# Raw-Bass fused pre-LN decoder layer: RoPE self-attention, latent cross-attention and FP8 gated FFN, with hand-written semaphores across five engines

A Trainium2 kernel in raw Bass, reviewed for correctness before it was run.

## The reference

~~~python
import numpy as np
import jax
import jax.numpy as jnp
def _softmax(x, axis=-1):
    return jax.nn.softmax(x, axis=axis)
def _gelu(x):
    return jax.nn.gelu(x, approximate=True)
def _silu(x):
    return jax.nn.silu(x)
def _sigmoid(x):
    return jax.nn.sigmoid(x)
def _layernorm(x, axis=-1, eps=1e-05):
    m = jnp.mean(x, axis=axis, keepdims=True)
    v = jnp.var(x, axis=axis, keepdims=True)
    return (x - m) / jnp.sqrt(v + eps)
def _scatter_add(tgt, idx, src, axis=0):
    return tgt.at[idx].add(src)
def _segment_sum(src, seg, n):
    return jax.ops.segment_sum(src, seg, n)
kernel_name = 'mk_decoder_preln_d1_seqx_r4_855813'
def setup_inputs(seed: int=0):
    np.random.seed(seed)
    _w = jnp.asarray
    def _rec_inputs():
        import jax
        import jax.numpy as jnp
        _rk = jax.random.key(seed)
        x = 7.22e-05 + 1 * jax.random.normal(jax.random.fold_in(_rk, 1), (8, 112, 512), jnp.float32)
        _lenS = 112 - jax.random.randint(jax.random.fold_in(_rk, 7), (8,), 0, max(1, 112 // 4) + 1, jnp.int32)
        _lenS2 = 375 - jax.random.randint(jax.random.fold_in(_rk, 8), (8,), 0, max(1, 375 // 4) + 1, jnp.int32)
        _ctx_512P = jax.random.normal(jax.random.fold_in(_rk, 11), (8, 16, 128), jnp.float32)
        _ctx_512c = jax.random.dirichlet(jax.random.fold_in(_rk, 511), 0.3 * jnp.ones((16,), jnp.float32), (8, 375))
        _ctx_512t = jnp.einsum('bsk,bkd->bsd', _ctx_512c, _ctx_512P)
        _ctx_512t = _ctx_512t * jax.lax.rsqrt(jnp.mean(jnp.square(_ctx_512t)) + 1e-12) * 0.953939
        ctx_512 = -0.000514642 + 1.00011 * (_ctx_512t + 0.3 * jax.random.normal(jax.random.fold_in(_rk, 611), (8, 375, 128), jnp.float32))
        return (x, ctx_512)
    x, ctx_512 = _rec_inputs()
    def _L0_attn_setup():
        import jax, jax.numpy as jnp
        import numpy as np
        N_HEADS = 16
        def _rope_tables(seq_len, head_dim, dtype=jnp.float32):
            pos = jnp.arange(seq_len, dtype=jnp.float32)[:, None]
            exps = -jnp.arange(0, head_dim, 2, dtype=jnp.float32) / head_dim
            thetas = jnp.repeat(jnp.power(10000.0, exps), 2)
            angles = pos * thetas[None, :]
            return (jnp.cos(angles).astype(dtype), jnp.sin(angles).astype(dtype))
        def _apply_rope(x, cos, sin):
            x_even = x[..., 0::2]
            x_odd = x[..., 1::2]
            x_rot = jnp.stack((-x_odd, x_even), axis=-1).reshape(x.shape)
            return x * cos[None, :, None, :] + x_rot * sin[None, :, None, :]
        key = jax.random.key(seed)
        ks = jax.random.split(key, 5)
        B, S, E = (2, 512, 512)
        scale = 1.0 / np.sqrt(E)
        return {'x': jax.random.normal(ks[0], (B, S, E), dtype=jnp.float32), 'Wq': jax.random.normal(ks[1], (E, E), dtype=jnp.float32) * scale, 'bq': jnp.zeros((E,), dtype=jnp.float32), 'Wk': jax.random.normal(ks[2], (E, E), dtype=jnp.float32) * scale, 'bk': jnp.zeros((E,), dtype=jnp.float32), 'Wv': jax.random.normal(ks[3], (E, E), dtype=jnp.float32) * scale, 'bv': jnp.zeros((E,), dtype=jnp.float32), 'Wo': jax.random.normal(ks[4], (E, E), dtype=jnp.float32) * scale, 'bo': jnp.zeros((E,), dtype=jnp.float32)}
    _L0_attn_all = _L0_attn_setup()
    _L0_attn_in = {k: v for k, v in _L0_attn_all.items() if k in ('Wq', 'bq', 'Wk', 'bk', 'Wv', 'bv', 'Wo', 'bo')}
    del _L0_attn_all
    def _L0_xattn_setup():
        import jax, jax.numpy as jnp
        import numpy as np
        B, S, H, NH, L = (2, 512, 512, 16, 128)
        HD = H // NH
        key = jax.random.key(seed)
        k1, k2, k3, k4, k5 = jax.random.split(key, 5)
        scale = 0.02
        return {'q': jax.random.normal(k1, (B, S, H), dtype=jnp.float32), 'latent_kv': jax.random.normal(k2, (B, S, L), dtype=jnp.float32), 'Wq': jax.random.normal(k3, (H, H), dtype=jnp.float32) * scale, 'Wkv_expand': jax.random.normal(k4, (2 * H, L), dtype=jnp.float32) * scale, 'Wout': jax.random.normal(k5, (H, H), dtype=jnp.float32) * scale}
    _L0_xattn_all = _L0_xattn_setup()
    _L0_xattn_in = {k: v for k, v in _L0_xattn_all.items() if k in ('Wq', 'Wkv_expand', 'Wout')}
    del _L0_xattn_all
    def _L0_ffn_setup():
        import jax, jax.numpy as jnp
        import numpy as np
        BF16 = jnp.bfloat16
        E4M3 = jnp.float8_e4m3fn
        FEATURES = 512
        HIDDEN = 2048
        B, S = (4, 512)
        def _qdot(x, w, out_dtype=BF16):
            return jnp.dot(x.astype(E4M3), w.astype(E4M3), preferred_element_type=out_dtype)
        key = jax.random.key(seed)
        k1, k2, k3 = jax.random.split(key, 3)
        x = jax.random.normal(k1, (B, S, FEATURES), dtype=BF16)
        w_gating = jax.random.normal(k2, (2, FEATURES, HIDDEN), dtype=jnp.float32) / np.sqrt(FEATURES)
        w_linear = jax.random.normal(k3, (HIDDEN, FEATURES), dtype=jnp.float32) / np.sqrt(HIDDEN)
        return {'x': x, 'w_gating': w_gating, 'w_linear': w_linear}
    _L0_ffn_all = _L0_ffn_setup()
    _L0_ffn_in = {k: v for k, v in _L0_ffn_all.items() if k in ('w_gating', 'w_linear')}
    del _L0_ffn_all
    return {'x': x, 'ctx_512': ctx_512, 'L0_attn_Wq': _L0_attn_in['Wq'], 'L0_attn_bq': _L0_attn_in['bq'], 'L0_attn_Wk': _L0_attn_in['Wk'], 'L0_attn_bk': _L0_attn_in['bk'], 'L0_attn_Wv': _L0_attn_in['Wv'], 'L0_attn_bv': _L0_attn_in['bv'], 'L0_attn_Wo': _L0_attn_in['Wo'], 'L0_attn_bo': _L0_attn_in['bo'], 'L0_xattn_Wq': _L0_xattn_in['Wq'], 'L0_xattn_Wkv_expand': _L0_xattn_in['Wkv_expand'], 'L0_xattn_Wout': _L0_xattn_in['Wout'], 'L0_ffn_w_gating': _L0_ffn_in['w_gating'], 'L0_ffn_w_linear': _L0_ffn_in['w_linear']}
def reference(x, ctx_512, L0_attn_Wq, L0_attn_bq, L0_attn_Wk, L0_attn_bk, L0_attn_Wv, L0_attn_bv, L0_attn_Wo, L0_attn_bo, L0_xattn_Wq, L0_xattn_Wkv_expand, L0_xattn_Wout, L0_ffn_w_gating, L0_ffn_w_linear):
    import jax
    import jax.numpy as jnp
    def _L0_attn_ref(x, Wq, bq, Wk, bk, Wv, bv, Wo, bo):
        import jax, jax.numpy as jnp
        import numpy as np
        N_HEADS = 16
        def _rope_tables(seq_len, head_dim, dtype=jnp.float32):
            pos = jnp.arange(seq_len, dtype=jnp.float32)[:, None]
            exps = -jnp.arange(0, head_dim, 2, dtype=jnp.float32) / head_dim
            thetas = jnp.repeat(jnp.power(10000.0, exps), 2)
            angles = pos * thetas[None, :]
            return (jnp.cos(angles).astype(dtype), jnp.sin(angles).astype(dtype))
        def _apply_rope(x, cos, sin):
            x_even = x[..., 0::2]
            x_odd = x[..., 1::2]
            x_rot = jnp.stack((-x_odd, x_even), axis=-1).reshape(x.shape)
            return x * cos[None, :, None, :] + x_rot * sin[None, :, None, :]
        B, S, E = x.shape
        H = N_HEADS
        D = E // H
        cos, sin = _rope_tables(S, D, x.dtype)
        q = (x @ Wq + bq).reshape(B, S, H, D)
        k = (x @ Wk + bk).reshape(B, S, H, D)
        v = (x @ Wv + bv).reshape(B, S, H, D)
        q = _apply_rope(q, cos, sin)
        k = _apply_rope(k, cos, sin)
        scores = jnp.einsum('bshd,bthd->bhst', q, k) / jnp.sqrt(jnp.asarray(D, x.dtype))
        causal = jnp.triu(jnp.ones((S, S), dtype=bool), k=1)
        scores = jnp.where(causal[None, None], -jnp.inf, scores)
        attn = jax.nn.softmax(scores, axis=-1)
        out = jnp.einsum('bhst,bthd->bshd', attn, v).reshape(B, S, E)
        return out @ Wo + bo
    def _L0_xattn_ref(q, latent_kv, Wq, Wkv_expand, Wout):
        import jax, jax.numpy as jnp
        import numpy as np
        B, S, H, NH, L = (2, 512, 512, 16, 128)
        HD = H // NH
        b, sq, _ = q.shape
        sk = latent_kv.shape[1]
        qp = q @ Wq.T
        kv = latent_kv @ Wkv_expand.T
        k, v = jnp.split(kv, 2, axis=-1)
        qh = qp.reshape(b, sq, NH, HD).transpose(0, 2, 1, 3)
        kh = k.reshape(b, sk, NH, HD).transpose(0, 2, 1, 3)
        vh = v.reshape(b, sk, NH, HD).transpose(0, 2, 1, 3)
        inv_sqrt_d = 1.0 / jnp.sqrt(jnp.float32(HD))
        scores = jnp.einsum('bhqd,bhkd->bhqk', qh, kh) * inv_sqrt_d
        causal = jnp.tril(jnp.ones((sq, sk), dtype=bool))
        scores = jnp.where(causal, scores, jnp.finfo(scores.dtype).min)
        attn = jax.nn.softmax(scores, axis=-1)
        out = jnp.einsum('bhqk,bhkd->bhqd', attn, vh)
        out = out.transpose(0, 2, 1, 3).reshape(b, sq, H)
        return out @ Wout.T
    def _L0_ffn_ref(x, w_gating, w_linear):
        import jax, jax.numpy as jnp
        import numpy as np
        BF16 = jnp.bfloat16
        E4M3 = jnp.float8_e4m3fn
        FEATURES = 512
        HIDDEN = 2048
        B, S = (4, 512)
        def _qdot(x, w, out_dtype=BF16):
            return jnp.dot(x.astype(E4M3), w.astype(E4M3), preferred_element_type=out_dtype)
        ff_gate = _qdot(x, w_gating[0])
        gate_value = jax.nn.gelu(ff_gate)
        ff1 = _qdot(x, w_gating[1])
        activations = gate_value * ff1
        outputs = _qdot(activations, w_linear)
        return outputs
    x = x + _L0_attn_ref(_layernorm(x, axis=-1), L0_attn_Wq, L0_attn_bq, L0_attn_Wk, L0_attn_bk, L0_attn_Wv, L0_attn_bv, L0_attn_Wo, L0_attn_bo)
    x = x + _L0_xattn_ref(_layernorm(x, axis=-1), ctx_512, L0_xattn_Wq, L0_xattn_Wkv_expand, L0_xattn_Wout)
    x = x + _L0_ffn_ref(_layernorm(x, axis=-1), L0_ffn_w_gating, L0_ffn_w_linear)
    return x
_drawn_inputs = setup_inputs
def setup_inputs(seed=0):
    import zlib
    import numpy as np
    out = dict(_drawn_inputs(seed))
    spreads = {'L0_attn_bq': (0.0, 0.1),
     'L0_attn_bk': (0.0, 0.286),
     'L0_attn_bv': (0.0, 0.1),
     'L0_attn_bo': (0.0, 0.1)}
    factors = {'L0_xattn_Wq': 4.264}
    for name, (base, spread) in spreads.items():
        noise = np.random.default_rng([zlib.crc32(name.encode()), seed]).standard_normal(out[name].shape)
        drawn = base * np.exp(spread * noise) if base else spread * noise
        out[name] = jnp.asarray(drawn.astype(out[name].dtype))
    for name, factor in factors.items():
        out[name] = (out[name] * factor).astype(out[name].dtype)
    return out
~~~

## The kernel

A first version; none has passed the check yet.

The kernel runs a whole decoder layer on one core, keeping the residual, transposed activations, Q, K and V in SBUF. Projections use a float32r high/low split for near-fp32 accuracy, the FFN uses FP8 with the reference's bf16 roundings, and the causal mask is added by an identity matmul. Weights stream through three staging slots while attention runs as a software pipeline over TensorE, VectorE, ScalarE and GpSimd. Cross-attention loads only the first 112 context tokens, since the causal mask hides the rest.

~~~python
from contextlib import ExitStack
import numpy as np
import concourse.bass as bass
from concourse import mybir
F32 = mybir.dt.float32
F32R = mybir.dt.float32r
BF16 = mybir.dt.bfloat16
F8 = mybir.dt.float8e4
ALU = mybir.AluOpType
ACT = mybir.ActivationFunctionType
AX_X = mybir.AxisListType.X
P = 128
B, S, E = 8, 112, 512
H, D = 16, 32
L = 128
F = 2048
N = B * S
NT = N // P
HALF = N // 2
KT = E // P
FT = F // P
RG = P // D
UNITS = B * RG
EPS = 1e-5
MASKED = -1.0e38
STAGE = 1024
SLOTS = 3
T_LAG, PV_LAG = 3, 4
PIECES = ([("wqk", k) for k in range(KT)] + [("wv", i) for i in range(2)] + [("wo", i) for i in range(2)]
          + [("wxkv", 0), ("ctx", 0)] + [("wxq", i) for i in range(2)] + [("ffn", i) for i in range(8)]
          + [("wxo", i) for i in range(2)] + [("ffn", i) for i in range(8, 24)])
SPLIT = [n for n, p in enumerate(PIECES) if p[0] != "ffn"]
DVE_LO = [0, 2, 4]
POOL_PIECES = [n for n in range(len(PIECES)) if n not in DVE_LO]
def piece_number(name, i):
    return PIECES.index((name, i))
def decoder_layer(nc, x, ctxT, wqk, bqk, wv, bv, wo, bo, wxq, wxkv, wxo, wg, wl, ident_in, ident_in16, rope_in, mask_in, out):
    with ExitStack() as stack:
        def sb(name, shape, dt):
            return stack.enter_context(nc.sbuf_tensor(name, shape, dt))
        def sem(name):
            return stack.enter_context(nc.semaphore(name))
        def over(name, shape, dt, at):
            return nc.alloc_sbuf_tensor_at(name, shape, dt, offset=at)
        xres = sb("xres", [P, NT, E], F32)
        xT_hi = sb("xT_hi", [P, KT, N], F32R)
        xT_lo = sb("xT_lo", [P, KT, N], F32R)
        qT = sb("qT", [P, KT, N], F32)
        kT = sb("kT", [P, KT, N], F32)
        v_sb = sb("v_sb", [S, B, E], F32)
        act8 = qT[:].rearrange("p k n -> p (k n)").bitcast(F8)[:, 0:FT * N].rearrange("p (c n) -> p c n", c=FT)
        w1_at = nc.sbuf_base
        w1_hi = sb("w1_hi", [P, KT, 2 * E], F32R)
        w1_lo = sb("w1_lo", [P, KT, 2 * E], F32R)
        wg8 = over("wg8", [P, KT, 2 * F], F8, w1_at)
        wl8 = over("wl8", [P, FT, E], F8, w1_at + KT * 2 * F)
        x8T = over("x8T", [P, KT, N], F8, w1_at + KT * 2 * F + FT * E)
        w2_hi = sb("w2_hi", [P, KT, E], F32R)
        w2_lo = sb("w2_lo", [P, KT, E], F32R)
        w3_hi = sb("w3_hi", [P, KT, E], F32R)
        w3_lo = sb("w3_lo", [P, KT, E], F32R)
        wxkv_hi = sb("wxkv_hi", [P, 2 * E], F32R)
        wxkv_lo = sb("wxkv_lo", [P, 2 * E], F32R)
        ctx_hi = sb("ctx_hi", [P, N], F32R)
        ctx_lo = sb("ctx_lo", [P, N], F32R)
        stage = sb("stage", [P, SLOTS, STAGE], F32)
        xhat = sb("xhat", [P, 2, E], F32)
        probs = sb("probs", [P, 4, HALF], F32)
        probsT = sb("probsT", [P, 2, HALF], F32)
        stats = sb("stats", [P, 3 * NT, 6], F32)
        moments = sb("moments", [P, 3 * NT, 2], F32)
        rstd = sb("rstd", [P, 3 * NT], F32)
        minus_half = sb("minus_half", [P, 1], F32)
        negmax = sb("negmax", [P, 4, RG], F32)
        sums = sb("sums", [P, 4, RG], F32)
        rsums = sb("rsums", [P, 4, RG], F32)
        ident = sb("ident", [P, P], F32)
        ident16 = sb("ident16", [P, P], BF16)
        mask = sb("mask", [P, S], BF16)
        rope = sb("rope", [P, 4, S], F32)
        bqk_sb = sb("bqk_sb", [P, 2 * KT], F32)
        bv_sb = sb("bv_sb", [P, E], F32)
        bo_sb = sb("bo_sb", [P, E], F32)
        bank = [stack.enter_context(nc.psum_tensor(f"bank{i}", [P, 512], F32)) for i in range(8)]
        WIDE = [bank[i] for i in (0, 1, 2, 7)]
        TURN = [bank[3], bank[4]]
        SIDE = [bank[5], bank[6]]
        ROWS = [bank[0], bank[1]]
        XQK = [bank[2], bank[7]]
        x_in = [sem(f"x_in{t}") for t in range(NT)]
        const_in = sem("const_in")
        bias_in = sem("bias_in")
        stage_in = [sem(f"stage_in{i}") for i in range(SLOTS)]
        hi_ready = sem("hi_ready")
        dve_piece = sem("dve_piece")
        pool_piece = sem("pool_piece")
        ident16_ready = sem("ident16_ready")
        half_ready = sem("half_ready")
        stats_ready = sem("stats_ready")
        moments_ready = sem("moments_ready")
        var_eps_ready = sem("var_eps_ready")
        rstd_ready = sem("rstd_ready")
        xhat_ready = sem("xhat_ready")
        turned = sem("turned")
        xT_hi_ready = sem("xT_hi_ready")
        xT_lo_ready = sem("xT_lo_ready")
        qk_done = sem("qk_done")
        qk_biased = sem("qk_biased")
        qk_swapped = sem("qk_swapped")
        qk_sin = sem("qk_sin")
        qk_cos = sem("qk_cos")
        qk_ready = sem("qk_ready")
        v_done = sem("v_done")
        v_ready = sem("v_ready")
        bo_added = sem("bo_added")
        scores_done = sem("scores_done")
        negmax_ready = sem("negmax_ready")
        exp_ready = sem("exp_ready")
        rsum_ready = sem("rsum_ready")
        probs_ready = sem("probs_ready")
        probs_turned = sem("probs_turned")
        probsT_ready = sem("probsT_ready")
        pv_done = sem("pv_done")
        oT_hi_ready = sem("oT_hi_ready")
        oT_lo_ready = sem("oT_lo_ready")
        rows_done = sem("rows_done")
        resid_ready = sem("resid_ready")
        xqk_done = sem("xqk_done")
        xqk_ready = sem("xqk_ready")
        gate_done = sem("gate_done")
        up_done = sem("up_done")
        gate16_ready = sem("gate16_ready")
        gelu_ready = sem("gelu_ready")
        up16_ready = sem("up16_ready")
        prod_ready = sem("prod_ready")
        act8_ready = sem("act8_ready")
        down_done = sem("down_done")
        down16_ready = sem("down16_ready")
        out_ready = sem("out_ready")
        stored = sem("stored")
        gate16 = probs[:, 0:2, :].rearrange("p a n -> p (a n)").bitcast(BF16)[:, 0:4 * HALF].rearrange(
            "p (a n) -> p a n", a=4)
        up16 = probs[:, 2:4, :].rearrange("p a n -> p (a n)").bitcast(BF16)[:, 0:4 * HALF].rearrange(
            "p (a n) -> p a n", a=4)
        down16 = probsT[:].rearrange("p a n -> p (a n)").bitcast(BF16)[:, 0:2 * E].rearrange(
            "p (a n) -> p a n", a=2)
        block = stack.enter_context(nc.Block())
        def wait_piece(eng, name, i):
            n = piece_number(name, i)
            if n in DVE_LO:
                eng.wait_ge(dve_piece, DVE_LO.index(n) + 1)
            else:
                eng.wait_ge(pool_piece, POOL_PIECES.index(n) + 1)
        def wait_staged(eng, n):
            eng.wait_ge(stage_in[n % SLOTS], 16 * (n // SLOTS + 1))
        def piece_ap(n, part):
            name, i = PIECES[n]
            if name == "wqk":
                return (w1_hi, w1_lo)[part][:, i, :]
            if name in ("wv", "wxq"):
                return (w2_hi, w2_lo)[part][:, 2 * i:2 * i + 2, :]
            if name in ("wo", "wxo"):
                return (w3_hi, w3_lo)[part][:, 2 * i:2 * i + 2, :]
            if name == "wxkv":
                return (wxkv_hi, wxkv_lo)[part][:, :]
            return (ctx_hi, ctx_lo)[part][:, :]
        def staged(n, like=None):
            name = PIECES[n][0]
            width = N if name == "ctx" else STAGE
            raw = stage[:, n % SLOTS, 0:width]
            return raw.rearrange("p (k n) -> p k n", k=2) if name in ("wv", "wxq", "wo", "wxo") else raw
        def source(n):
            name, i = PIECES[n]
            if name == "wqk":
                return wqk[i * P:(i + 1) * P, :]
            if name in ("wv", "wo", "wxq", "wxo"):
                w = {"wv": wv, "wo": wo, "wxq": wxq, "wxo": wxo}[name]
                return w.rearrange("(k p) n -> p k n", p=P)[:, 2 * i:2 * i + 2, :]
            if name == "wxkv":
                return wxkv[:, :]
            if name == "ctx":
                return ctxT[:, :, 0:S]
            if i < 16:
                return wg[i // 4 * P:(i // 4 + 1) * P, i % 4 * STAGE:(i % 4 + 1) * STAGE]
            return wl.rearrange("(c p) n -> p c n", p=P)[:, 2 * (i - 16):2 * (i - 16) + 2, :]
        def staged_dst(n):
            name, i = PIECES[n]
            raw = stage[:, n % SLOTS, :]
            if name == "ctx":
                return raw[:, 0:N].rearrange("p (b s) -> p b s", b=B)
            if name in ("wv", "wxq", "wo", "wxo") or (name == "ffn" and i >= 16):
                return raw.rearrange("p (k n) -> p k n", k=2)
            return raw
        @block.sync
        def _(sp):
            for t in range(NT):
                sp.dma_start(xres[:, t, :], x[t * P:(t + 1) * P, :]).then_inc(x_in[t], 16)
                if t == 0:
                    sp.dma_start(ident[:], ident_in).then_inc(const_in, 16)
            for n in range(len(PIECES)):
                if n >= SLOTS:
                    wait_piece(sp, *PIECES[n - SLOTS])
                sp.dma_start(staged_dst(n), source(n)).then_inc(stage_in[n % SLOTS], 16)
            for t in range(NT):
                sp.wait_ge(out_ready, t + 1)
                sp.dma_start(out[t * P:(t + 1) * P, :], xhat[:, t % 2, :]).then_inc(stored, 16)
            sp.wait_ge(stored, 16 * NT)
        def hi_of(act, n):
            wait_staged(act, n)
            name = PIECES[n][0]
            if name == "wxq":
                act.wait_ge(v_done, B)
            if name == "wxo":
                act.wait_ge(rows_done, NT)
            nc.scalar.activation(piece_ap(n, 0), staged(n), ACT.Copy).then_inc(hi_ready, 1)
        def lo_of(eng, n):
            eng.wait_ge(hi_ready, SPLIT.index(n) + 1)
            engine, signal = (nc.vector, dve_piece) if n in DVE_LO else (nc.gpsimd, pool_piece)
            engine.tensor_tensor(piece_ap(n, 1), staged(n), piece_ap(n, 0).bitcast(F32),
                                 ALU.subtract).then_inc(signal, 1)
        @block.gpsimd
        def _(pool):
            nc.gpsimd.memset(minus_half[:], -0.5).then_inc(half_ready, 1)
            def rstd_of(first, count, at):
                cols = slice(first, first + count)
                pool.wait_ge(moments_ready, first + count)
                nc.gpsimd.tensor_scalar(rstd[:, cols], moments[:, cols, 1], EPS, None, ALU.add)\
                    .then_inc(var_eps_ready, 1)
                pool.wait_ge(var_eps_ready, at + 1)
                nc.gpsimd.tensor_tensor(rstd[:, cols], rstd[:, cols], minus_half[:].to_broadcast([P, count]),
                                        ALU.pow).then_inc(rstd_ready, 1)
            def cast8(n):
                i = PIECES[n][1]
                wait_staged(pool, n)
                if i == 0:
                    pool.wait_ge(qk_done, 2 * 2 * KT)
                if i < 16:
                    dst = wg8[:, i // 4, i % 4 * STAGE:(i % 4 + 1) * STAGE]
                    src = stage[:, n % SLOTS, :]
                else:
                    dst = wl8[:, 2 * (i - 16):2 * (i - 16) + 2, :]
                    src = stage[:, n % SLOTS, :].rearrange("p (k n) -> p k n", k=2)
                nc.gpsimd.tensor_copy(dst, src, saturate=True).then_inc(pool_piece, 1)
            pool.wait_ge(half_ready, 1)
            rstd_of(0, 2, 0)
            rstd_of(2, NT - 2, 1)
            for n in (1, 3, 5):
                lo_of(pool, n)
            pool.wait_ge(const_in, 16 * 5)
            for i in range(2 * 2 * KT):
                m = i % (2 * KT)
                pool.wait_ge(qk_biased, i + 1)
                if i >= 2:
                    pool.wait_ge(qk_ready, i - 1)
                cos = rope[:, 0 if m < KT else 2, :]
                nc.gpsimd.tensor_tensor(
                    probs[:, 2 + i % 2, :].rearrange("p (b s) -> p b s", b=B // 2),
                    probs[:, i % 2, :].rearrange("p (b s) -> p b s", b=B // 2),
                    cos.unsqueeze(1).to_broadcast([P, B // 2, S]), ALU.mult).then_inc(qk_cos, 1)
            pool.wait_ge(bias_in, 16 * 2)
            def attention(a):
                for u in range(UNITS):
                    g = UNITS * a + u
                    pool.wait_ge(rsum_ready, g + 1)
                    pr = probs[0:S, g % 4, :].rearrange("p (t k) -> p t k", t=RG)
                    nc.gpsimd.tensor_tensor(pr, pr, rsums[0:S, g % 4, :].unsqueeze(2).to_broadcast([S, RG, S]),
                                            ALU.mult).then_inc(probs_ready, 1)
                    if a == 0:
                        if u % 3 == 1 and u // 3 < NT:
                            t = u // 3
                            pool.wait_ge(xhat_ready, t + 1)
                            nc.gpsimd.tensor_tensor(xres[:, t, :], xres[:, t, :], bo_sb[:], ALU.add)\
                                .then_inc(bo_added, 1)
                        if u % 3 == 2 and u // 3 < 6:
                            lo_of(pool, 6 + u // 3)
                        if 20 <= u < 28:
                            cast8(12 + u - 20)
                    else:
                        if u in (2, 5):
                            lo_of(pool, 20 + u // 3)
                        if u >= 6 and u % 3 != 2 and 22 + (u - 6) // 3 * 2 + u % 3 < len(PIECES):
                            cast8(22 + (u - 6) // 3 * 2 + u % 3)
            attention(0)
            for t in range(NT):
                rstd_of(NT + t, 1, 2 + t)
            attention(1)
            for t in range(NT):
                rstd_of(2 * NT + t, 1, 2 + NT + t)
        @block.scalar
        def _(act):
            act.dma_start(ident16[:], ident_in16).then_inc(const_in, 16)
            act.dma_start(mask[0:S, :], mask_in).then_inc(const_in, 16)
            act.dma_start(rope[:], rope_in).then_inc(const_in, 16)
            act.dma_start(bqk_sb[:], bqk).then_inc(const_in, 16)
            act.dma_start(bv_sb[:], bv.rearrange("(a n) -> a n", a=1).to_broadcast([P, E])).then_inc(bias_in, 16)
            act.dma_start(bo_sb[:], bo.rearrange("(a n) -> a n", a=1).to_broadcast([P, E])).then_inc(bias_in, 16)
            def hi_of_tile(t):
                act.wait_ge(turned, t + 1)
                src = TURN[t % 2][:, :].rearrange("p (k n) -> p k n", k=KT)
                j = t % NT
                if t < 2 * NT:
                    nc.scalar.activation(xT_hi[:, :, j * P:(j + 1) * P], src, ACT.Copy).then_inc(xT_hi_ready, 1)
                else:
                    if j == 0:
                        act.wait_ge(qk_done, 2 * 2 * KT)
                    nc.scalar.activation(x8T[:, :, j * P:(j + 1) * P], src, ACT.Copy, saturate=True)\
                        .then_inc(xT_hi_ready, 1)
            for t in range(NT):
                if t < 6:
                    hi_of(act, t)
                hi_of_tile(t)
            act.wait_ge(const_in, 16 * 5)
            for i in range(2 * 2 * KT):
                act.wait_ge(qk_done, i + 1)
                if i >= 2:
                    act.wait_ge(qk_swapped, i - 1)
                    act.wait_ge(qk_cos, i - 1)
                m = i % (2 * KT)
                nc.scalar.activation(probs[:, i % 2, :], WIDE[i % 4][:, 0:HALF], ACT.Identity,
                                     bias=bqk_sb[:, m:m + 1]).then_inc(qk_biased, 1)
            act.wait_ge(qk_ready, 2 * 2 * KT)
            def attention(a):
                for s in range(UNITS + PV_LAG):
                    if s < UNITS:
                        g = UNITS * a + s
                        act.wait_ge(negmax_ready, g + 1)
                        if g >= 4:
                            act.wait_ge(probs_turned, g - 3)
                            act.wait_ge(rsum_ready, g - 3)
                        for t in range(RG):
                            last = nc.scalar.activation(
                                probs[0:S, g % 4, t * S:(t + 1) * S], WIDE[g % 4][0:S, t * S:(t + 1) * S], ACT.Exp,
                                bias=negmax[0:S, g % 4, t:t + 1], accum_out=sums[0:S, g % 4, t:t + 1])
                        last.then_inc(exp_ready, 1)
                        if a == 0 and s % 3 == 2 and s // 3 < 6:
                            hi_of(act, 6 + s // 3)
                        if a == 1 and s in (2, 5):
                            hi_of(act, 20 + s // 3)
                    u = s - PV_LAG
                    if u >= 0 and u % RG == RG - 1:
                        b = u // RG
                        act.wait_ge(pv_done, UNITS * a + u + 1)
                        nc.scalar.activation(xT_hi[:, :, b * S:(b + 1) * S],
                                             SIDE[b % 2][:, 0:HALF].rearrange("p (r q) -> p r q", r=RG),
                                             ACT.Copy).then_inc(oT_hi_ready, 1)
            attention(0)
            for t in range(NT):
                hi_of_tile(NT + t)
            for i in range(4 * KT):
                act.wait_ge(xqk_done, i + 1)
                m, h = i % KT, i // KT % 2
                dst = (kT if i < 2 * KT else qT)[:, m, h * HALF:(h + 1) * HALF]
                nc.scalar.activation(dst, XQK[i % 2][:, 0:HALF], ACT.Copy,
                                     scale=1.0 if i < 2 * KT else float(D) ** -0.5).then_inc(xqk_ready, 1)
            attention(1)
            for t in range(NT):
                hi_of_tile(2 * NT + t)
            for s in range(2 * FT + 1):
                if s < 2 * FT:
                    act.wait_ge(gate_done, s + 1)
                    if s >= 2:
                        act.wait_ge(gelu_ready, s - 1)
                    nc.scalar.activation(gate16[:, s % 2, :], ROWS[s % 2][:, 0:HALF], ACT.Copy)\
                        .then_inc(gate16_ready, 1)
                if s >= 1:
                    i = s - 1
                    act.wait_ge(gate16_ready, i + 1)
                    if i >= 2:
                        act.wait_ge(prod_ready, i - 1)
                    nc.scalar.activation(gate16[:, 2 + i % 2, :], gate16[:, i % 2, :], ACT.Gelu_apprx_tanh)\
                        .then_inc(gelu_ready, 1)
            for t in range(NT):
                act.wait_ge(down_done, t + 1)
                if t >= 2:
                    act.wait_ge(out_ready, t - 1)
                nc.scalar.activation(down16[:, t % 2, :], TURN[t % 2][:, :], ACT.Copy).then_inc(down16_ready, 1)
        @block.vector
        def _(dve):
            swap_halves = [(i + D // 2) % D for i in range(D)]
            def stats_of(t):
                j = t % NT
                nc.vector.bn_stats(stats[:, t, :], xres[:, j, :]).then_inc(stats_ready, 1)
                dve.wait_ge(stats_ready, t + 1)
                nc.vector.bn_aggr(moments[:, t, :], stats[:, t, :]).then_inc(moments_ready, 1)
            def normalise(t, rstd_count):
                dve.wait_ge(rstd_ready, rstd_count)
                if t >= 2:
                    dve.wait_ge(turned, t - 1)
                nc.vector.tensor_scalar(xhat[:, t % 2, :], xres[:, t % NT, :], moments[:, t, 0:1], rstd[:, t:t + 1],
                                        ALU.subtract, ALU.mult).then_inc(xhat_ready, 1)
            def lo_of_tile(t):
                dve.wait_ge(xT_hi_ready, t + 1)
                j = t % NT
                src = TURN[t % 2][:, :].rearrange("p (k n) -> p k n", k=KT)
                nc.vector.tensor_tensor(xT_lo[:, :, j * P:(j + 1) * P], src,
                                        xT_hi[:, :, j * P:(j + 1) * P].bitcast(F32),
                                        ALU.subtract).then_inc(xT_lo_ready, 1)
            for t in range(NT):
                dve.wait_ge(x_in[t], 16)
                stats_of(t)
            for t in range(NT + 1):
                if t < NT:
                    normalise(t, 1 if t < 2 else 2)
                if t >= 1:
                    lo_of_tile(t - 1)
                    if t - 1 < 6 and t - 1 in DVE_LO:
                        lo_of(dve, t - 1)
            dve.wait_ge(const_in, 16 * 5)
            dve.wait_ge(bias_in, 16 * 2)
            def v_out(i, biased):
                b = i % B
                dve.wait_ge(v_done, i + 1)
                if biased:
                    nc.vector.tensor_tensor(v_sb[:, b, :], SIDE[i % 2][0:S, :], bv_sb[0:S, :], ALU.add)\
                        .then_inc(v_ready, 1)
                else:
                    nc.vector.tensor_copy(v_sb[:, b, :], SIDE[i % 2][0:S, :]).then_inc(v_ready, 1)
            for h in range(2):
                for m in range(2 * KT):
                    i = h * 2 * KT + m
                    swapped = probsT[:, i % 2, :]
                    swapped3 = swapped.rearrange("p (b s) -> p b s", b=B // 2)
                    dve.wait_ge(qk_biased, i + 1)
                    if i >= 2:
                        dve.wait_ge(qk_ready, i - 1)
                    nc.vector.stream_shuffle(swapped, probs[:, i % 2, :], swap_halves).then_inc(qk_swapped, 1)
                    dve.wait_ge(qk_swapped, i + 1)
                    sin = rope[:, 1 if m < KT else 3, :]
                    nc.vector.tensor_tensor(swapped3, swapped3, sin.unsqueeze(1).to_broadcast([P, B // 2, S]),
                                            ALU.mult).then_inc(qk_sin, 1)
                    dve.wait_ge(qk_sin, i + 1)
                    dve.wait_ge(qk_cos, i + 1)
                    dst = (qT if m < KT else kT)[:, m % KT, h * HALF:(h + 1) * HALF]
                    nc.vector.tensor_tensor(dst, probs[:, 2 + i % 2, :], swapped, ALU.add).then_inc(qk_ready, 1)
                for b in range(B // 2):
                    v_out(h * B // 2 + b, True)
            def attention(a):
                for s in range(UNITS + PV_LAG):
                    if s < UNITS:
                        g = UNITS * a + s
                        dve.wait_ge(scores_done, g + 1)
                        if g >= 4:
                            dve.wait_ge(exp_ready, g - 3)
                        nc.vector.tensor_reduce(negmax[0:S, g % 4, :],
                                                WIDE[g % 4][0:S, 0:HALF].rearrange("p (t k) -> p t k", t=RG),
                                                AX_X, ALU.max, negate=True).then_inc(negmax_ready, 1)
                    u = s - 1
                    if 0 <= u < UNITS:
                        g = UNITS * a + u
                        dve.wait_ge(exp_ready, g + 1)
                        if g >= 4:
                            dve.wait_ge(probs_ready, g - 3)
                        nc.vector.reciprocal(rsums[0:S, g % 4, :], sums[0:S, g % 4, :]).then_inc(rsum_ready, 1)
                    u = s - T_LAG
                    if 0 <= u < UNITS:
                        g = UNITS * a + u
                        dve.wait_ge(probs_turned, g + 1)
                        if g >= 2:
                            dve.wait_ge(pv_done, g - 1)
                        nc.vector.tensor_copy(probsT[0:S, g % 2, :], TURN[g % 2][0:S, 0:HALF])\
                            .then_inc(probsT_ready, 1)
                    u = s - PV_LAG
                    if u >= 0 and u % RG == RG - 1:
                        b = u // RG
                        dve.wait_ge(oT_hi_ready, B * a + b + 1)
                        nc.vector.tensor_tensor(xT_lo[:, :, b * S:(b + 1) * S],
                                                SIDE[b % 2][:, 0:HALF].rearrange("p (r q) -> p r q", r=RG),
                                                xT_hi[:, :, b * S:(b + 1) * S].bitcast(F32),
                                                ALU.subtract).then_inc(oT_lo_ready, 1)
            def residual(a):
                for s in range(NT + 2):
                    if s < NT:
                        t = NT * a + s
                        dve.wait_ge(rows_done, t + 1)
                        if a == 0:
                            dve.wait_ge(bo_added, s + 1)
                        nc.vector.tensor_tensor(xres[:, s, :], ROWS[s % 2][:, :], xres[:, s, :], ALU.add)\
                            .then_inc(resid_ready, 1)
                        dve.wait_ge(resid_ready, t + 1)
                        stats_of(NT * (a + 1) + s)
                    if 0 <= s - 1 < NT:
                        normalise(NT * (a + 1) + s - 1, 2 + NT * a + s)
                    if a == 0 and s >= 2:
                        lo_of_tile(NT + s - 2)
            attention(0)
            residual(0)
            for b in range(B):
                v_out(B + b, False)
            attention(1)
            residual(1)
            for s in range(2 * FT + 2):
                if s < 2 * FT:
                    dve.wait_ge(up_done, s + 1)
                    if s >= 2:
                        dve.wait_ge(prod_ready, s - 1)
                    nc.vector.tensor_copy(up16[:, s % 2, :], XQK[s % 2][:, 0:HALF]).then_inc(up16_ready, 1)
                i = s - 1
                if 0 <= i < 2 * FT:
                    dve.wait_ge(gelu_ready, i + 1)
                    dve.wait_ge(up16_ready, i + 1)
                    if i >= 2:
                        dve.wait_ge(act8_ready, i - 1)
                    nc.vector.tensor_tensor(up16[:, 2 + i % 2, :], gate16[:, 2 + i % 2, :], up16[:, i % 2, :],
                                            ALU.mult).then_inc(prod_ready, 1)
                i = s - 2
                if i >= 0:
                    dve.wait_ge(prod_ready, i + 1)
                    nc.vector.tensor_copy(act8[:, i % FT, i // FT * HALF:(i // FT + 1) * HALF],
                                          up16[:, 2 + i % 2, :], saturate=True).then_inc(act8_ready, 1)
            for t in range(NT):
                dve.wait_ge(down16_ready, t + 1)
                if t >= 2:
                    dve.wait_ge(stored, 16 * (t - 1))
                nc.vector.tensor_tensor(xhat[:, t % 2, :], down16[:, t % 2, :], xres[:, t, :], ALU.add)\
                    .then_inc(out_ready, 1)
        @block.tensor
        def _(pe):
            def turn_tile(t):
                pe.wait_ge(xhat_ready, t + 1)
                if t >= 2:
                    if t - 2 < 2 * NT:
                        pe.wait_ge(xT_lo_ready, t - 1)
                    else:
                        pe.wait_ge(xT_hi_ready, t - 1)
                for k in range(KT):
                    last = nc.tensor.transpose(TURN[t % 2][:, k * P:(k + 1) * P], xhat[:, t % 2, k * P:(k + 1) * P],
                                               ident[:])
                last.then_inc(turned, 1)
            def product(dst, pairs):
                for k, (lh, ll, rh, rl) in enumerate(pairs):
                    nc.tensor.matmul(dst, lh, rh, start=(k == 0), stop=False)
                    nc.tensor.matmul(dst, lh, rl, start=False, stop=False)
                    last = nc.tensor.matmul(dst, ll, rh, start=False, stop=(k == len(pairs) - 1))
                return last
            pe.wait_ge(const_in, 16 * 5)
            for t in range(NT):
                turn_tile(t)
            for h in range(2):
                half = slice(h * HALF, (h + 1) * HALF)
                pe.wait_ge(xT_lo_ready, -(-(h + 1) * HALF // P))
                for m in range(2 * KT):
                    i = h * 2 * KT + m
                    if i == 0:
                        for k in range(KT):
                            wait_piece(pe, "wqk", k)
                    if i >= 4:
                        pe.wait_ge(qk_biased, i - 3)
                    cols = slice(m * P, (m + 1) * P)
                    product(WIDE[i % 4][:, 0:HALF],
                            [(w1_hi[:, k, cols], w1_lo[:, k, cols], xT_hi[:, k, half], xT_lo[:, k, half])
                             for k in range(KT)]).then_inc(qk_done, 1)
                if h == 0:
                    wait_piece(pe, "wv", 0)
                    wait_piece(pe, "wv", 1)
                for b in range(h * B // 2, (h + 1) * B // 2):
                    if b >= 2:
                        pe.wait_ge(v_ready, b - 1)
                    rows = slice(b * S, (b + 1) * S)
                    product(SIDE[b % 2][0:S, :],
                            [(xT_hi[:, k, rows], xT_lo[:, k, rows], w2_hi[:, k, :], w2_lo[:, k, :])
                             for k in range(KT)]).then_inc(v_done, 1)
            def scores(a, u):
                g, b, r = UNITS * a + u, u // RG, u % RG
                if a == 0:
                    pe.wait_ge(qk_ready, 2 * KT * (1 if b < B // 2 else 2))
                if g >= 4:
                    pe.wait_ge(exp_ready, g - 3)
                dst = WIDE[g % 4]
                nc.tensor.matmul(dst[0:S, 0:HALF], ident16[0:S, 0:S],
                                 mask[0:S, :].unsqueeze(1).to_broadcast([S, RG, S]), start=True, stop=False)
                rows, pos = slice(r * D, (r + 1) * D), slice(b * S, (b + 1) * S)
                for t in range(RG):
                    last = nc.tensor.matmul(dst[0:S, t * S:(t + 1) * S], qT[rows, t, pos], kT[rows, t, pos],
                                            start=False, stop=(t == RG - 1))
                last.then_inc(scores_done, 1)
            def turn_probs(a, u):
                g = UNITS * a + u
                pe.wait_ge(probs_ready, g + 1)
                if g >= 2:
                    pe.wait_ge(probsT_ready, g - 1)
                for t in range(RG):
                    cols = slice(t * S, (t + 1) * S)
                    last = nc.tensor.transpose(TURN[g % 2][0:S, cols], probs[0:S, g % 4, cols], ident[0:S, 0:S])
                last.then_inc(probs_turned, 1)
            def probs_v(a, u):
                g, b, r = UNITS * a + u, u // RG, u % RG
                pe.wait_ge(probsT_ready, g + 1)
                if r == 0:
                    pe.wait_ge(v_ready, B * a + b + 1)
                    if a or b >= 2:
                        pe.wait_ge(oT_lo_ready, B * a + b - 1)
                for t in range(RG):
                    head = RG * t + r
                    last = nc.tensor.matmul(SIDE[b % 2][t * D:(t + 1) * D, r * S:(r + 1) * S],
                                            v_sb[:, b, head * D:(head + 1) * D],
                                            probsT[0:S, g % 2, t * S:(t + 1) * S], start=True, stop=True)
                last.then_inc(pv_done, 1)
            def attention(a):
                for s in range(UNITS + PV_LAG):
                    if s < UNITS:
                        scores(a, s)
                    if 0 <= s - T_LAG < UNITS:
                        turn_probs(a, s - T_LAG)
                    if s >= PV_LAG:
                        probs_v(a, s - PV_LAG)
            def output_projection(a, name):
                wait_piece(pe, name, 0)
                wait_piece(pe, name, 1)
                pe.wait_ge(exp_ready, UNITS * (a + 1))
                pe.wait_ge(probsT_ready, UNITS * (a + 1))
                for s in range(NT + 2):
                    if s < NT:
                        pe.wait_ge(oT_lo_ready, B * a + min(B, -(-(s + 1) * P // S)))
                        if s >= 2:
                            pe.wait_ge(resid_ready, NT * a + s - 1)
                        rows = slice(s * P, (s + 1) * P)
                        product(ROWS[s % 2][:, :],
                                [(xT_hi[:, k, rows], xT_lo[:, k, rows], w3_hi[:, k, :], w3_lo[:, k, :])
                                 for k in range(KT)]).then_inc(rows_done, 1)
                    if s >= 2:
                        turn_tile(NT * (a + 1) + s - 2)
            attention(0)
            output_projection(0, "wo")
            wait_piece(pe, "ctx", 0)
            for i in range(2 * KT):
                m, h = i % KT, i // KT
                if i >= 2:
                    pe.wait_ge(xqk_ready, i - 1)
                cols, half = slice(m * P, (m + 1) * P), slice(h * HALF, (h + 1) * HALF)
                product(XQK[i % 2][:, 0:HALF], [(wxkv_hi[:, cols], wxkv_lo[:, cols], ctx_hi[:, half], ctx_lo[:, half])])\
                    .then_inc(xqk_done, 1)
            pe.wait_ge(oT_lo_ready, B)
            for b in range(B):
                if b >= 2:
                    pe.wait_ge(v_ready, B + b - 1)
                rows = slice(b * S, (b + 1) * S)
                product(SIDE[b % 2][0:S, :], [(ctx_hi[:, rows], ctx_lo[:, rows], wxkv_hi[:, E:], wxkv_lo[:, E:])])\
                    .then_inc(v_done, 1)
            wait_piece(pe, "wxq", 1)
            for i in range(2 * KT, 4 * KT):
                m, h = i % KT, i // KT - 2
                if m == 0:
                    pe.wait_ge(xT_lo_ready, NT + -(-(h + 1) * HALF // P))
                pe.wait_ge(xqk_ready, i - 1)
                cols, half = slice(m * P, (m + 1) * P), slice(h * HALF, (h + 1) * HALF)
                product(XQK[i % 2][:, 0:HALF],
                        [(w2_hi[:, k, cols], w2_lo[:, k, cols], xT_hi[:, k, half], xT_lo[:, k, half])
                         for k in range(KT)]).then_inc(xqk_done, 1)
            pe.wait_ge(xqk_ready, 4 * KT)
            pe.wait_ge(resid_ready, NT)
            pe.wait_ge(xT_lo_ready, 2 * NT)
            attention(1)
            output_projection(1, "wxo")
            wait_piece(pe, "ffn", 23)
            pe.wait_ge(xT_hi_ready, 3 * NT)
            pe.wait_ge(resid_ready, 2 * NT)
            for s in range(2 * FT):
                c, h = s % FT, s // FT
                half = slice(h * HALF, (h + 1) * HALF)
                if s >= 2:
                    pe.wait_ge(gate16_ready, s - 1)
                for k in range(KT):
                    last = nc.tensor.matmul(ROWS[s % 2][:, 0:HALF], wg8[:, k, c * P:(c + 1) * P], x8T[:, k, half],
                                            start=(k == 0), stop=(k == KT - 1))
                last.then_inc(gate_done, 1)
                if s >= 2:
                    pe.wait_ge(up16_ready, s - 1)
                for k in range(KT):
                    last = nc.tensor.matmul(XQK[s % 2][:, 0:HALF], wg8[:, k, F + c * P:F + (c + 1) * P],
                                            x8T[:, k, half], start=(k == 0), stop=(k == KT - 1))
                last.then_inc(up_done, 1)
            for t in range(NT):
                pe.wait_ge(act8_ready, FT if (t + 1) * P <= HALF else 2 * FT)
                if t >= 2:
                    pe.wait_ge(down16_ready, t - 1)
                for c in range(FT):
                    last = nc.tensor.matmul(TURN[t % 2][:, :], act8[:, c, t * P:(t + 1) * P], wl8[:, c, :],
                                            start=(c == 0), stop=(c == FT - 1))
                last.then_inc(down_done, 1)
def kernel(x, ctx_512, L0_attn_Wq, L0_attn_bq, L0_attn_Wk, L0_attn_bk, L0_attn_Wv, L0_attn_bv, L0_attn_Wo,
           L0_attn_bo, L0_xattn_Wq, L0_xattn_Wkv_expand, L0_xattn_Wout, L0_ffn_w_gating, L0_ffn_w_linear):
    import ml_dtypes
    import concourse.bacc as bacc
    from concourse.bass_utils import run_bass_kernel_spmd
    def arr(a):
        return np.asarray(a)
    order = np.arange(E).reshape(H, D // 2, 2).transpose(0, 2, 1).reshape(-1)
    rows = np.arange(E).reshape(KT, RG, D).transpose(1, 0, 2).reshape(-1)
    pos = np.arange(S, dtype=np.float32)
    theta = np.power(np.float32(10000.0), -np.arange(0, D, 2, dtype=np.float32) / np.float32(D)).astype(np.float32)
    angle = (pos[None, :] * theta[:, None]).astype(np.float32)
    cos = np.tile(np.cos(angle), (2 * RG, 1))
    sin = np.tile(np.concatenate([-np.sin(angle), np.sin(angle)]), (RG, 1))
    scale = np.float32(D ** -0.5)
    rope = np.stack([cos * scale, sin * scale, cos, sin], axis=1).astype(np.float32)
    ident = np.eye(P, dtype=np.float32)
    mask = np.where(np.arange(S)[None, :] > np.arange(S)[:, None], MASKED, 0.0).astype(ml_dtypes.bfloat16)
    feeds = {
        "x": arr(x).reshape(N, E),
        "ctxT": np.ascontiguousarray(arr(ctx_512).transpose(2, 0, 1)),
        "wqk": np.ascontiguousarray(np.concatenate([arr(L0_attn_Wq)[:, order], arr(L0_attn_Wk)[:, order]], axis=1)),
        "bqk": np.ascontiguousarray(np.concatenate([arr(L0_attn_bq)[order], arr(L0_attn_bk)[order]])
                                    .reshape(2 * KT, P).T),
        "wv": arr(L0_attn_Wv),
        "bv": arr(L0_attn_bv),
        "wo": np.ascontiguousarray(arr(L0_attn_Wo)[rows]),
        "bo": arr(L0_attn_bo),
        "wxq": np.ascontiguousarray(arr(L0_xattn_Wq).T),
        "wxkv": np.ascontiguousarray(arr(L0_xattn_Wkv_expand).T),
        "wxo": np.ascontiguousarray(arr(L0_xattn_Wout).T[rows]),
        "wg": np.ascontiguousarray(arr(L0_ffn_w_gating).transpose(1, 0, 2).reshape(E, 2 * F)),
        "wl": arr(L0_ffn_w_linear),
        "ident": ident,
        "ident16": ident.astype(ml_dtypes.bfloat16),
        "rope": rope,
        "mask": mask,
    }
    nc = bacc.Bacc("TRN2", target_bir_lowering=False, num_devices=1)
    ap = {name: nc.dram_tensor(f"in_{name}", a.shape, mybir.dt.from_np(a.dtype), kind="ExternalInput").ap()
          for name, a in feeds.items()}
    out = nc.dram_tensor("out", (N, E), F32, kind="ExternalOutput").ap()
    decoder_layer(nc, ap["x"], ap["ctxT"], ap["wqk"], ap["bqk"], ap["wv"], ap["bv"], ap["wo"], ap["bo"], ap["wxq"],
                  ap["wxkv"], ap["wxo"], ap["wg"], ap["wl"], ap["ident"], ap["ident16"], ap["rope"], ap["mask"], out)
    result = run_bass_kernel_spmd(nc, [{f"in_{name}": a for name, a in feeds.items()}], core_ids=[0])
    return result.results[0]["out"].reshape(B, S, E)
~~~

## The check

The check is the build for the chip, then a run in the instruction-level simulator with its race detector on. The run must end, and the outputs must be finite and agree with the reference within bounds. The ways it can end:

A. it passes
B. a data race: two accesses to the same memory (SBUF, PSUM or DRAM) that nothing orders, a PSUM bank conflict among them
C. a semaphore race: a wait that different increments can meet, or an increment or clear that is not ordered with a wait and can change what the wait sees
D. deadlock or hang: instructions wait on each other for ever, whether the build finds the cycle, the simulator stops, or the run times out
E. NaN or inf turns up in an output or on the way
F. wrong values: finite, but they differ from the reference by more than the check allows
G. a read of memory that was never written or still holds another tile's data, or an access out of bounds
H. the build refuses the kernel: no space, an operand or instruction that the hardware rules do not allow, or a check of the builder such as low-precision accumulation
I. the chip stops the program with an error

## The review, before the run

**Space.** The SBUF tensors total about 204 KB per partition, under the roughly 208 KiB usable. `wg8`, `wl8` and `x8T` take 28160 of the 32768 bytes of `w1_hi`/`w1_lo`. `act8` fills `qT` exactly (14336 bytes). The eight PSUM tensors are one bank each.

**Weight pieces.** Pool finishes 1, 3, 5, 6–11, 12–19, 20, 21, 22–37, which is the order of `POOL_PIECES`. The last cast falls at u=28 (22+14+1=37). ACT's `hi_ready` order matches `SPLIT`. Each slot has its own `stage_in` and is reloaded only after `wait_piece` of n−3. Reuse of `w1`, `w2` and `w3` is guarded by `qk_done` 16, `v_done` 8 and `rows_done` 7. Safe.

**QK phase.** `probs` and `probsT` reuse is covered by `qk_swapped`, `qk_cos` and `qk_ready`. `scores` for b=0 waits only for `qk_ready` 8, though WIDE then held products 12–15. PE has already waited for `v_ready` 5 at b=6, and DVE signals that after all sixteen `qk_ready`, so it is ordered. The first `probs_v` into SIDE is likewise ordered through `probsT_ready`, after every `v_out`.

**Attention.** For unit g, `negmax`, `sums`, `rsums`, `probs`, `probsT`, TURN and WIDE each have a reuse wait at the right distance (g−3 for four slots, g−1 for two). The step order has no cycle. Pool's `lo_of` at u needs only ACT's step u.

**Phase changes.** ROWS and XQK reuse WIDE banks after `exp_ready` 32 or 64. Attention 1 starts after `xqk_ready` 16, `resid_ready` 7 and `xT_lo_ready` 14. LN2 overwrites columns of `xT_hi` only after the projection of those rows, by PE order. No two engines meet in one bank.

**Same-engine dependencies.** bn_stats to bn_aggr, add-eps to pow, shuffle to multiply to add, copy to GELU, and product to FP8 all have explicit self-waits.

**Layout.** `order` gives even/odd halves, and `swap_halves` with signed sine is the right rotation. `rows` gives (4t+r)·32+d, matching SIDE partition t·32+d and column block r. The mask matmul opens the bank; the four score matmuls accumulate on their own columns.

**Numerics.** −1e38 stays finite, and every row has an unmasked key. FP8 values stay far from saturation, and the bf16 roundings follow the reference.

**Input semaphores.** `x_in` has one semaphore per tile. `const_in` and `bias_in` are only ever waited on at their full totals (80 and 32), so no subset of DMAs can satisfy them.

**Least trusted: `stored`.** SP issues store t after only `sp.wait_ge(out_ready, t + 1)`, and every store does `.then_inc(stored, 16)` on one semaphore. DVE reuses an `xhat` slot after `dve.wait_ge(stored, 16 * (t - 1))`.

At t=2 the wait is for 16. Store 0 (slot 0) and store 1 (slot 1) may both be in flight, since `out_ready` 2 was signalled before this wait. Store 1's increments, or a mix of both, can make 16 while store 0 still reads slot 0. At t=3 the wait is for 32, with stores 0, 1 and 2 as candidates.

Nothing makes SP wait for one store before issuing the next. The Trainium skill's "DMA: Bandwidth & Descriptors" says completion is not FIFO per issuing engine, and asks for one semaphore per in-flight slot. `stage_in` follows that rule and `stored` does not. The final wait for 16·7 is sound, but the intermediate waits are not. A detector that treats same-queue stores as ordered would accept it, which is the main route to a pass.

**Remaining doubt.** Builder acceptance is open for Pool `ALU.pow`, `saturate=True`, and the 3-D broadcast moving operand against a 2-D destination.

Chances: A 26, B 6, C 48, D 2, E 2, F 5, G 2, H 8, I 1.

Forecast: C

## The result

The version failed with a semaphore race.

~~~text
SemaphoreRace: DVE (I-2600) waits for semaphore $158 stored >= 16, which can be met by SP (I-137) (incremented it to 16) and also by SP (I-139) (incremented it to 32): on hardware the wait may pass after either.
~~~

## The repair

A later version passed the same check. Against the failing version:

~~~diff
--- before.py
+++ after.py
@@ -30,8 +30,8 @@
           + [("wxkv", 0), ("ctx", 0)] + [("wxq", i) for i in range(2)] + [("ffn", i) for i in range(8)]
           + [("wxo", i) for i in range(2)] + [("ffn", i) for i in range(8, 24)])
 SPLIT = [n for n, p in enumerate(PIECES) if p[0] != "ffn"]
-DVE_LO = [0, 2, 4]
-POOL_PIECES = [n for n in range(len(PIECES)) if n not in DVE_LO]
+DVE_PIECES = [n for n, p in enumerate(PIECES) if p[0] == "ffn" or n in (0, 2, 4)]
+POOL_PIECES = [n for n in range(len(PIECES)) if n not in DVE_PIECES]
 def piece_number(name, i):
     return PIECES.index((name, i))
 def decoder_layer(nc, x, ctxT, wqk, bqk, wv, bv, wo, bo, wxq, wxkv, wxo, wg, wl, ident_in, ident_in16, rope_in, mask_in, out):
@@ -137,7 +137,7 @@
         down_done = sem("down_done")
         down16_ready = sem("down16_ready")
         out_ready = sem("out_ready")
-        stored = sem("stored")
+        stored = [sem(f"stored{i}") for i in range(2)]
         gate16 = probs[:, 0:2, :].rearrange("p a n -> p (a n)").bitcast(BF16)[:, 0:4 * HALF].rearrange(
             "p (a n) -> p a n", a=4)
         up16 = probs[:, 2:4, :].rearrange("p a n -> p (a n)").bitcast(BF16)[:, 0:4 * HALF].rearrange(
@@ -147,8 +147,8 @@
         block = stack.enter_context(nc.Block())
         def wait_piece(eng, name, i):
             n = piece_number(name, i)
-            if n in DVE_LO:
-                eng.wait_ge(dve_piece, DVE_LO.index(n) + 1)
+            if n in DVE_PIECES:
+                eng.wait_ge(dve_piece, DVE_PIECES.index(n) + 1)
             else:
                 eng.wait_ge(pool_piece, POOL_PIECES.index(n) + 1)
         def wait_staged(eng, n):
@@ -203,8 +203,9 @@
                 sp.dma_start(staged_dst(n), source(n)).then_inc(stage_in[n % SLOTS], 16)
             for t in range(NT):
                 sp.wait_ge(out_ready, t + 1)
-                sp.dma_start(out[t * P:(t + 1) * P, :], xhat[:, t % 2, :]).then_inc(stored, 16)
-            sp.wait_ge(stored, 16 * NT)
+                sp.dma_start(out[t * P:(t + 1) * P, :], xhat[:, t % 2, :]).then_inc(stored[t % 2], 16)
+            sp.wait_ge(stored[0], 16 * (-(-NT // 2)))
+            sp.wait_ge(stored[1], 16 * (NT // 2))
         def hi_of(act, n):
             wait_staged(act, n)
             name = PIECES[n][0]
@@ -215,7 +216,7 @@
             nc.scalar.activation(piece_ap(n, 0), staged(n), ACT.Copy).then_inc(hi_ready, 1)
         def lo_of(eng, n):
             eng.wait_ge(hi_ready, SPLIT.index(n) + 1)
-            engine, signal = (nc.vector, dve_piece) if n in DVE_LO else (nc.gpsimd, pool_piece)
+            engine, signal = (nc.vector, dve_piece) if n in DVE_PIECES else (nc.gpsimd, pool_piece)
             engine.tensor_tensor(piece_ap(n, 1), staged(n), piece_ap(n, 0).bitcast(F32),
                                  ALU.subtract).then_inc(signal, 1)
         @block.gpsimd
@@ -229,18 +230,6 @@
                 pool.wait_ge(var_eps_ready, at + 1)
                 nc.gpsimd.tensor_tensor(rstd[:, cols], rstd[:, cols], minus_half[:].to_broadcast([P, count]),
                                         ALU.pow).then_inc(rstd_ready, 1)
-            def cast8(n):
-                i = PIECES[n][1]
-                wait_staged(pool, n)
-                if i == 0:
-                    pool.wait_ge(qk_done, 2 * 2 * KT)
-                if i < 16:
-                    dst = wg8[:, i // 4, i % 4 * STAGE:(i % 4 + 1) * STAGE]
-                    src = stage[:, n % SLOTS, :]
-                else:
-                    dst = wl8[:, 2 * (i - 16):2 * (i - 16) + 2, :]
-                    src = stage[:, n % SLOTS, :].rearrange("p (k n) -> p k n", k=2)
-                nc.gpsimd.tensor_copy(dst, src, saturate=True).then_inc(pool_piece, 1)
             pool.wait_ge(half_ready, 1)
             rstd_of(0, 2, 0)
             rstd_of(2, NT - 2, 1)
@@ -273,13 +262,9 @@
                                 .then_inc(bo_added, 1)
                         if u % 3 == 2 and u // 3 < 6:
                             lo_of(pool, 6 + u // 3)
-                        if 20 <= u < 28:
-                            cast8(12 + u - 20)
                     else:
                         if u in (2, 5):
                             lo_of(pool, 20 + u // 3)
-                        if u >= 6 and u % 3 != 2 and 22 + (u - 6) // 3 * 2 + u % 3 < len(PIECES):
-                            cast8(22 + (u - 6) // 3 * 2 + u % 3)
             attention(0)
             for t in range(NT):
                 rstd_of(NT + t, 1, 2 + t)
@@ -395,6 +380,18 @@
                 nc.vector.tensor_tensor(xT_lo[:, :, j * P:(j + 1) * P], src,
                                         xT_hi[:, :, j * P:(j + 1) * P].bitcast(F32),
                                         ALU.subtract).then_inc(xT_lo_ready, 1)
+            def cast8(n):
+                i = PIECES[n][1]
+                wait_staged(dve, n)
+                if i == 0:
+                    dve.wait_ge(qk_done, 2 * 2 * KT)
+                if i < 16:
+                    dst = wg8[:, i // 4, i % 4 * STAGE:(i % 4 + 1) * STAGE]
+                    src = stage[:, n % SLOTS, :]
+                else:
+                    dst = wl8[:, 2 * (i - 16):2 * (i - 16) + 2, :]
+                    src = stage[:, n % SLOTS, :].rearrange("p (k n) -> p k n", k=2)
+                nc.vector.tensor_copy(dst, src, saturate=True).then_inc(dve_piece, 1)
             for t in range(NT):
                 dve.wait_ge(x_in[t], 16)
                 stats_of(t)
@@ -403,7 +400,7 @@
                     normalise(t, 1 if t < 2 else 2)
                 if t >= 1:
                     lo_of_tile(t - 1)
-                    if t - 1 < 6 and t - 1 in DVE_LO:
+                    if t - 1 < 6 and t - 1 in DVE_PIECES:
                         lo_of(dve, t - 1)
             dve.wait_ge(const_in, 16 * 5)
             dve.wait_ge(bias_in, 16 * 2)
@@ -459,6 +456,10 @@
                             dve.wait_ge(pv_done, g - 1)
                         nc.vector.tensor_copy(probsT[0:S, g % 2, :], TURN[g % 2][0:S, 0:HALF])\
                             .then_inc(probsT_ready, 1)
+                    if a == 0 and 20 <= s < 28:
+                        cast8(12 + s - 20)
+                    if a == 1 and 6 <= s < 30 and s % 3 != 2:
+                        cast8(22 + (s - 6) // 3 * 2 + s % 3)
                     u = s - PV_LAG
                     if u >= 0 and u % RG == RG - 1:
                         b = u // RG
@@ -510,7 +511,7 @@
             for t in range(NT):
                 dve.wait_ge(down16_ready, t + 1)
                 if t >= 2:
-                    dve.wait_ge(stored, 16 * (t - 1))
+                    dve.wait_ge(stored[t % 2], 16 * (t // 2))
                 nc.vector.tensor_tensor(xhat[:, t % 2, :], down16[:, t % 2, :], xres[:, t, :], ALU.add)\
                     .then_inc(out_ready, 1)
         @block.tensor
~~~

## Which parts matter

Each of these was run through the same check:

- only the part of the repair at lines 276 to 282 (from `if 20 <= u < 28:`) of the failing version: deadlocked ("DeadlockException: Deadlock detected! / simulate(): machine quiescent with 51 timeline(s) still parked — deadlock: /   core 0 I-1922: parked on SemWait { wait: SyncWait { sync_type: semaphore, id: 136, ant_name: Some("exp_ready"), wait_mode: sem_ge_imm, wait_value: Some(36), wait_reg: None }, receive_overhead_ns: 11 }")

## Why

**Fault.** All seven output stores count on one semaphore. SP does `sp.wait_ge(out_ready, t + 1)` and then `sp.dma_start(out[t * P:(t + 1) * P, :], xhat[:, t % 2, :]).then_inc(stored, 16)`. It never waits for one store before issuing the next. DVE guards reuse of an `xhat` slot with `dve.wait_ge(stored, 16 * (t - 1))`.

**Arithmetic.** The wait value is 16 only at t=2, so DVE (I-2600) is that trip. It is about to write slot 0, so it needs store 0 to be finished.

By then DVE has issued both adds that raise `out_ready` to 2, so SP may already have issued stores 0 and 1. Store 2 needs `out_ready` 3, which DVE gives only after this wait. The two SP increments in the message, to 16 and to 32, are therefore those of stores 0 and 1.

Nothing orders store 1's increment against the wait. The value 16 thus does not say that store 0 is done, and the tool reports that the wait "can be met by" either.

The same holds at t=3 to t=6: the wait asks for t−1 stores while t may already have been issued. The tool printed only the first case.

**What removes it.** Three places in the repair do:
- `stored = [sem(f"stored{i}") for i in range(2)]` makes one semaphore per `xhat` slot.
- `.then_inc(stored[t % 2], 16)` counts each store on its own slot's semaphore.
- `dve.wait_ge(stored[t % 2], 16 * (t // 2))` waits on that slot.

At t=2 only store 0 can have counted on `stored[0]`. At t=3 only store 1 can have counted on `stored[1]`. At t=4 the wait for 32 needs stores 0 and 2, and store 4 cannot be issued until `out_ready` 5. Each wait now asks for the full total that its semaphore can hold at that point, so this is a cure and does not merely silence the check.

The two final waits, for 16·4 and 16·3, follow from the split of seven stores.

**What has nothing to do with it.** `DVE_PIECES`, the moved `cast8` and its new call sites shift the FP8 weight casts from GpSimd to VectorE. They never touch `stored`.

The run of parts shows only that the removed Pool calls need their DVE replacements. With those calls gone, nothing signals pieces 12 to 19 or 22 to 37:
- Pool reaches `pool_piece` 9. SP needs 10 for piece 12 before it can load piece 15, so it stops there.
- On ACT, in `attention(1)`, `hi_of(act, 20 + s // 3)` at s=2 follows the exp that makes `exp_ready` 35 and precedes the one that would make 36. It waits for piece 20, which is never staged.
- On DVE, the reciprocal for u=3 comes at s=4 and waits for `exp_ready` 36. That is the value in the message.

So DVE waits for ACT, ACT for SP's load, and SP for a cast that no engine issues.

**Not settled.** The `stored` lines alone were not run. The failing version stopped at the race, and no output comparison is shown for it. Whether leaving the casts on GpSimd would also pass is therefore open.

## On a chip

It could do harm on a chip, though no chip run of this kernel is shown. The Trainium skill's "DMA: Bandwidth & Descriptors" says each of up to 16 DMA engines posts its own increment, and that two in-flight DMAs sharing one semaphore can fill a count before the first has finished. If some engines had posted for both stores and others for neither, DVE could overwrite `xhat` slot 0 while store 0 still read it, putting tile 2's values in tile 0's rows; whether the timing ever allows this is not shown.

## The review in hindsight

The review forecast C and named the right wait. The deciding step was setting the issue condition beside the reuse condition: "Store 0 (slot 0) and store 1 (slot 1) may both be in flight, since `out_ready` 2 was signalled before this wait." From there it compared 16 with what two stores can contribute. It also contrasted `stored` with `stage_in`, which already had one semaphore per slot.

One detail is broader than its source. "Store 1's increments, or a mix of both, can make 16" counts store 1 alone as a route. The skill page says an engine's increment lands only after every earlier write from that engine. If both stores run on all 16 engines, the mix is the route that remains on hardware. The tool's wording ("after either") does not make that distinction, and the forecast does not depend on it.

The doubts about builder acceptance did not come true for this version: the failure came from the race check, not from the build.

## What to carry to other kernels

When one DMA semaphore covers a ring of buffers, count at each wait how many transfers may already have been issued. If that exceeds the number the wait asks for, and the issuer never waits for one transfer before issuing the next, the value does not identify which transfer finished. Use one semaphore per in-flight slot, and check that the next increment on it can be issued only after the wait has passed. When work moves to another engine, move the calls and their completion signals together: removing one side alone deadlocked here, and the tool's message named a semaphore far from the missing signal.
